# A change to a kernel

A Trainium2 kernel in raw Bass. Each change is traced through the code before it is run; then its result is given, and at the end why.

## The inputs

From the reference program:

~~~python
kernel_name = 'mk_seq_postln_d1_jaxref_r4_ce4fcf'
_drawn_inputs = setup_inputs
def setup_inputs(seed: int=0):
    np.random.seed(seed)
    _w = jnp.asarray
    def _L0_attn_setup():
        import jax, jax.numpy as jnp
        import numpy as np
        B, N, D = (2, 512, 256)
        H, FD, HD = (16, 16, 64)
        ENC = 128
        EPS = 1e-12
        RD = 4.0
        RRD = 2.0
        R2 = float(np.sqrt(2.0))
        def taylor_exp(x):
            x2 = (x[..., :, None] * x[..., None, :]).reshape(*x.shape[:-1], FD * FD) / R2
            return jnp.concatenate([jnp.ones_like(x[..., :1]), x / RRD, x2 / RD], axis=-1)
        key = jax.random.key(seed)
        ks = jax.random.split(key, 7)
        s = 1.0 / np.sqrt(D)
        x = jax.random.normal(ks[0], (B, N, D), dtype=jnp.float32)
        Wq = jax.random.normal(ks[1], (H * FD, D), dtype=jnp.float32) * s
        Wk = jax.random.normal(ks[2], (H * FD, D), dtype=jnp.float32) * s
        Wv = jax.random.normal(ks[3], (H * HD, D), dtype=jnp.float32) * s
        Wk_enc = jax.random.normal(ks[4], (H * FD, D), dtype=jnp.float32) * s
        Wv_enc = jax.random.normal(ks[5], (H * HD, D), dtype=jnp.float32) * s
        Wout = jax.random.normal(ks[6], (D, H * HD), dtype=jnp.float32) * s
        return {'x': x, 'Wq': Wq, 'Wk': Wk, 'Wv': Wv, 'Wk_enc': Wk_enc, 'Wv_enc': Wv_enc, 'Wout': Wout}
    _L0_attn_in = _L0_attn_setup()
    def _L0_ffn_setup():
        import jax, jax.numpy as jnp
        import numpy as np
        E, H, I = (8, 256, 1024)
        B, S = (4, 512)
        key = jax.random.key(seed)
        k0, k1, k2, k3 = jax.random.split(key, 4)
        s = 0.02
        return {'hidden_states': jax.random.normal(k0, (B, S, H), dtype=jnp.float32), 'w1': jax.random.normal(k1, (E, H, I), dtype=jnp.float32) * s, 'b1': jnp.zeros((E, I), dtype=jnp.float32), 'w2': jax.random.normal(k2, (E, I, H), dtype=jnp.float32) * s, 'b2': jnp.zeros((E, H), dtype=jnp.float32), 'wr': jax.random.normal(k3, (H, E), dtype=jnp.float32) * s, 'br': jnp.zeros((E,), dtype=jnp.float32)}
    _L0_ffn_in = _L0_ffn_setup()
    _d = {'L0_attn_x': _L0_attn_in['x'], 'L0_attn_Wq': _L0_attn_in['Wq'], 'L0_attn_Wk': _L0_attn_in['Wk'], 'L0_attn_Wv': _L0_attn_in['Wv'], 'L0_attn_Wk_enc': _L0_attn_in['Wk_enc'], 'L0_attn_Wv_enc': _L0_attn_in['Wv_enc'], 'L0_attn_Wout': _L0_attn_in['Wout'], 'L0_ffn_w1': _L0_ffn_in['w1'], 'L0_ffn_b1': _L0_ffn_in['b1'], 'L0_ffn_w2': _L0_ffn_in['w2'], 'L0_ffn_b2': _L0_ffn_in['b2'], 'L0_ffn_wr': _L0_ffn_in['wr'], 'L0_ffn_br': _L0_ffn_in['br']}
    _x0 = _d['L0_attn_x']
    _d['L0_attn_x'] = jax.random.normal(jax.random.fold_in(jax.random.key(seed), 1), (8, 512, 256), dtype=_x0.dtype)
    del _x0
    return _d
def setup_inputs(seed=0):
    import zlib
    import numpy as np
    out = dict(_drawn_inputs(seed))
    spreads = {'L0_ffn_b1': (0.0, 0.409), 'L0_ffn_b2': (0.0, 0.1), 'L0_ffn_br': (0.0, 0.1)}
    factors = {}
    for name, (base, spread) in spreads.items():
        noise = np.random.default_rng([zlib.crc32(name.encode()), seed]).standard_normal(out[name].shape)
        drawn = base * np.exp(spread * noise) if base else spread * noise
        out[name] = jnp.asarray(drawn.astype(out[name].dtype))
    for name, factor in factors.items():
        out[name] = (out[name] * factor).astype(out[name].dtype)
    return out
~~~

## The kernel

This version passes the check below. Parts that the changes do not touch are left out, as marked.

~~~python
from contextlib import ExitStack
import numpy as np
import concourse.bass as bass
from concourse import mybir
F32 = mybir.dt.float32
F32R = mybir.dt.float32r
BF16 = mybir.dt.bfloat16
I32 = mybir.dt.int32
ALU = mybir.AluOpType
ACT = mybir.ActivationFunctionType
AX = mybir.AxisListType
P = 128
B, N, D = 8, 512, 256
H, FD, HD = 16, 16, 64
NT = N // P
KD = D // P
PAIRS = H // 2
PM = 4
NK = N + P
E, I = 8, 1024
TOK = B * N
TT = TOK // P
IC = I // P
SLOTS = TT + E - 1
CQ = float(1.0 / (4.0 * np.sqrt(2.0)))
HALF_ROOT = float(np.sqrt(0.5))
EPS_Z, EPS_LN = 1e-12, 1e-5
SKIP = 2 * TOK
UNITS, GAPS, WIDTH = 4, 32, 1792
UNIT_BLOCKS = [[(NT, 0, 0)], [(0, 0, 0)], [(3, 384, 0), (1, 128, 128)], [(2, 256, 0)]]
UNIT_AT, UNIT_COLS = [0, 512, 1024, 1536], [512, 512, 512, 256]
FIXED, FIXES = [0, 2, 4, 6], 6
RING, ATT, INV = 4, 14, 4
V_LATE_AT = {0: 0, 1: 1, 2: 2, 3: 3, 5: 4}
QK_AT = {10: 0, 12: 1, 14: 2, 25: 3, 27: 4}
OUT_AT = {15: 0, 17: 1, 19: 2, 21: 3}
V_EARLY_AT = {16: 0, 18: 1, 20: 2, 22: 3, 24: 4}
TURN_AT, ROUTER_AT = {26: 0, 28: 1}, 30
XH_GAP, XL_GAP = 6, 7
NORM_AT = {4: 0, 5: 1, 6: 2, 8: 3, 9: 4, 10: 5, 12: 6, 13: 7}
INVERT_GAP, MOMENTS_GAP, CENTRE_GAP, RSTD_GAP = 1, 22, 24, 23
COPY_UNIT, DEN_UNIT = 0, 3
QH = N // 2
def piece_numbers():
    order = []
    for b in range(B):
        for g in range(GAPS):
# ... lines 48 to 61 left out
PIECE_NO = piece_numbers()
def attention_and_experts(nc, xT_in, x_in, wqk_in, wv_in, wo_in, w1_in, b1_in, w2_in, b2_in, wr_in, br_in, out):
    ybuf = nc.dram_tensor("attention_rows", [TOK + 1, D], F32).ap()
    inv_rows = nc.dram_tensor("inv_rows", [H, N], F32).ap()
    k_rows = nc.dram_tensor("k_rows", [2, H, 4, FD, NK], F32).ap()
    q_rows = nc.dram_tensor("q_rows", [2, H, 4, FD, N], F32).ap()
    with ExitStack() as ctx:
        def sem(name):
            return ctx.enter_context(nc.semaphore(name))
        logits = ctx.enter_context(nc.sbuf_tensor("logits", [P, TT, E], F32))
        ident = ctx.enter_context(nc.sbuf_tensor("ident", [P, P], F32))
        tables = (
            ctx.enter_context(nc.sbuf_tensor("falling", [P, E], F32)),
            ctx.enter_context(nc.sbuf_tensor("tile_starts", [P, TT], F32)),
            ctx.enter_context(nc.sbuf_tensor("count128", [P, P], F32)),
            ctx.enter_context(nc.sbuf_tensor("before", [P, P], BF16)),
            ctx.enter_context(nc.sbuf_tensor("ones", [P, P], BF16)),
            ctx.enter_context(nc.sbuf_tensor("ones32", [P, TT], F32)),
        )
        attention(nc, sem, xT_in, x_in, wqk_in, wv_in, wo_in, wr_in, br_in, ybuf, inv_rows, k_rows, q_rows,
                  logits, ident, tables)
        experts(nc, sem, w1_in, b1_in, w2_in, b2_in, ybuf, logits, ident, tables, out)
def attention(nc, sem, xT_in, x_in, wqk_in, wv_in, wo_in, wr_in, br_in, ybuf, inv_rows, k_rows, q_rows,
              logits, ident, tables):
    falling, tile_starts, count128, before, ones, ones32 = tables
    with ExitStack() as ctx:
        def sb(name, shape, dt=F32):
            return ctx.enter_context(nc.sbuf_tensor(name, shape, dt))
        def ps(name, shape):
            return ctx.enter_context(nc.psum_tensor(name, shape, F32))
# ... lines 92 to 96 left out
        xT = sb("xT", [P, KD, N])
# ... lines 98 to 105 left out
        att = sb("att", [P, ATT, N])
        den_sb = sb("den_sb", [P, QH])
        inv = sb("inv", [P, INV, N])
        y = sb("y", [P, NT, D])
        yT = sb("yT", [P, NT * KD, P])
        mask = sb("mask", [P, 2 * P])
        onehot = sb("onehot", [P, 63])
# ... lines 113 to 128 left out
        x_split = sem("x_split")
# ... lines 130 to 136 left out
        normalised = sem("normalised")
        piece_full, piece_read = sem("piece_full"), sem("piece_read")
        qk_hi = sem("qk_hi")
        enc_ready = sem("enc_ready")
        first_full, first_low, first_copied = sem("first_full"), sem("first_low"), sem("first_copied")
        paired, picked, spread, out_full, out_read = (sem(n) for n in ("paired", "picked", "spread", "out_full",
                                                                       "out_read"))
        y_step, rstd_step, y_ready = sem("y_step"), sem("rstd_step"), sem("y_ready")
        y_stored = sem("y_stored")
        STEPS = 2 * NT
# ... lines 147 to 153 left out
        def nth(b, kind, i):
            return PIECE_NO[b, kind, i]
        block = ctx.enter_context(nc.Block())
        @block.sync
        def _(sp):
            def load_x(b):
                if b > 0:
                    sp.wait_ge(x_split, 2 * b)
                sp.dma_start(xT[:, :, :], xT_in[b]).then_inc(xT_loaded, 16)
            def load_rows(b):
                if b > 0:
                    sp.wait_ge(y_stored, 16 * b)
                    sp.wait_ge(piece_full, nth(b - 1, "turn", 1) + 1)
                sp.dma_start(y[:, :, :], x_in[b]).then_inc(y_loaded, 16)
            def send(b, m):
                if b >= 2:
                    for r in range(RING // 2):
                        sp.wait_ge(op_ready[r], 64 * (b - 1))
                heads = slice(8 * m, 8 * m + 8)
                def low_made(i):
                    if b == 0:
                        sp.wait_ge(first_low, i + 1)
                    else:
                        sp.wait_ge(piece_read, nth(b, "qk", i) + 1)
                sp.wait_ge(qk_hi, 5 * b + 3 * m + 1)
                for c in (0, 3):
                    sp.dma_start(q_rows[b % 2, heads, c, :, :], qh[:, m, :].bitcast(F32)).then_inc(kq_sent, 16)
                low_made(3 * m)
                for c in (1, 2):
                    sp.dma_start(q_rows[b % 2, heads, c, :, :], ql[:, m, :].bitcast(F32)).then_inc(kq_sent, 16)
                sp.wait_ge(qk_hi, 5 * b + (3, 5)[m])
                for c in (0, 2):
                    sp.dma_start(k_rows[b % 2, heads, c, :, :], kh[:, m, :].bitcast(F32)).then_inc(kq_sent, 16)
                low_made((2, 4)[m])
                for c in (1, 3):
                    sp.dma_start(k_rows[b % 2, heads, c, :, :], kl[:, m, :].bitcast(F32)).then_inc(kq_sent, 16)
            def gather(b, g):
                n = b * PAIRS // 2 + g
                sp.wait_ge(kq_sent, 128 * (2 * b + g // 2 + 1))
                if n >= RING // 2:
                    sp.wait_ge(scored, UNITS * 2 * (n - RING // 2 + 1))
                at, heads = n * 2 % RING, slice(4 * g, 4 * g + 4)
                sp.dma_start(kop[:, at:at + 2, :].bitcast(F32),
                             k_rows[b % 2, heads].rearrange("(p s) c i n -> (s c i) p n", p=2))\
                    .then_inc(op_ready[n % 2], 16)
                sp.dma_start(qop[:, at:at + 2, :].bitcast(F32),
                             q_rows[b % 2, heads].rearrange("(p s) c i n -> (s c i) p n", p=2))\
                    .then_inc(op_ready[n % 2], 16)
# ... lines 202 to 221 left out
            def store_rows(b):
                sp.wait_ge(y_ready, NT * (b + 1))
                sp.dma_start(ybuf[1:TOK + 1, :].rearrange("(b t p) d -> b p t d", p=P, t=NT)[b],
                             y[:, :, :]).then_inc(y_stored, 16)
            load_x(0)
            for n in range(7):
                src = wqk_in[:, n, :] if n < 3 else wv_in[:, n - 3, :]
                sp.dma_start(staged(n), src).then_inc(w_loaded[n], 16)
# ... lines 230 to 238 left out
            for b in range(B):
# ... lines 240 to 247 left out
                if b > 0:
                    for g in range(2, PAIRS // 2):
                        load_inverse(b - 1, g)
                gather(b, 3)
                if b + 1 < B:
                    send(b + 1, 0)
                    gather(b + 1, 0)
                if b > 0:
                    store_rows(b - 1)
                if b + 1 < B:
                    send(b + 1, 1)
                    gather(b + 1, 1)
                if b > 0:
                    load_rows(b)
            store_rows(B - 1)
            sp.wait_ge(y_stored, 16 * B)
        @block.gpsimd
        def _(pool):
            pool.memset(den_sb[:, :], 0.0).then_inc(zeroed, 1)
            pool.memset(ident[:, :], 0.0).then_inc(filled, 1)
# ... lines 268 to 328 left out
        def _(act):
# ... lines 330 to 336 left out
            def add_half(n):
                act.wait_ge(squared, UNITS * n + 1)
                act.activation(w[:, n % 2, :, 0:N], w[:, n % 2, :, 0:N], ACT.Identity, bias=0.5).then_inc(enc_ready, 1)
# ... lines 340 to 353 left out
                bank = first_bank[i] if b == 0 else piece[:, :]
                src = bank[:, 0:2 * P].rearrange("p (m n) -> p m n", m=2) if i == 2 else bank
                act.activation(dst, src, ACT.Copy, scale=CQ if i in (0, 3) else 1.0).then_inc(qk_hi, 1)
            def split_x_high(b):
                act.wait_ge(xT_loaded, 16 * (b + 1))
                act.wait_ge(piece_full, nth(b - 1, "v", 9) + 1)
                act.activation(xh[:, :, :], xT[:, :, :], ACT.Copy).then_inc(x_split, 1)
            def copy_turned(b, k):
                act.wait_ge(piece_full, nth(b, "turn", k) + 1)
                bank = osum[1] if b == B - 1 and k == 1 else piece
                act.activation(yT[:, 4 * k:4 * k + 4, :], bank[:, :].rearrange("p (t n) -> p t n", n=P),
                               ACT.Copy).then_inc(piece_read, 1)
            def copy_att(n):
                act.wait_ge(weighed, UNITS * (n + 1))
                if n == 0:
                    act.wait_ge(w_split, 22)
                if n >= ATT:
                    act.wait_ge(piece_full, nth((n - ATT) // PAIRS, "out", NT - 1) + 1)
                act.activation(att[:, n % ATT, :], osum[n % 2][:, :], ACT.Copy).then_inc(att_copied, 1)
# ... lines 373 to 389 left out
            for b in range(B):
# ... lines 391 to 405 left out
                            add_half(b * PAIRS + p + 1)
                    if u == COPY_UNIT and b * PAIRS + p > 0:
                        copy_att(b * PAIRS + p - 1)
                copy_den(b)
            copy_att(B * PAIRS - 1)
            copy_turned(B - 1, 0)
            copy_turned(B - 1, 1)
        @block.vector
        def _(dve):
# ... lines 415 to 427 left out
            def split_x_low(b):
                dve.wait_ge(xT_loaded, 16 * (b + 1))
                dve.wait_ge(x_split, 2 * b + 1)
                dve.tensor_tensor(xl[:, :, :], xT[:, :, :], xh[:, :, :].bitcast(F32), ALU.subtract).then_inc(x_split, 1)
            def low_qk(b, i):
                dve.wait_ge(qk_hi, 5 * b + i + 1)
                hi = (qh[:, 0, :], kh[:, 0, 0:N], kh[:, :, N:NK], qh[:, 1, :], kh[:, 1, 0:N])[i]
                dst = (ql[:, 0, :], kl[:, 0, 0:N], kl[:, :, N:NK], ql[:, 1, :], kl[:, 1, 0:N])[i]
# ... lines 436 to 448 left out
            def invert(b):
                dve.wait_ge(den_copied, b + 1)
                dve.reciprocal(den_sb[:, :], den_sb[:, :]).then_inc(inverted, 1)
# ... lines 452 to 475 left out
            def residual(b, t):
                dve.wait_ge(piece_full, nth(b, "out", t) + 1)
                dve.wait_ge(y_loaded, 16 * (b + 1))
                dve.tensor_tensor(y[:, t, :], piece[:, 0:D], y[:, t, :], ALU.add).then_inc(piece_read, 1)
                dve.wait_ge(piece_read, nth(b, "out", t) + 1)
                dve.bn_stats(stats[:, t, :], y[:, t, :]).then_inc(y_step, 1)
# ... lines 482 to 514 left out
            for b in range(B):
                for g in range(GAPS):
# ... lines 517 to 524 left out
                        finish_weights(n, u)
                    if b + 1 < B and g == XL_GAP:
                        split_x_low(b + 1)
                    if b > 0 and g == INVERT_GAP:
                        invert(b - 1)
                    if b > 0 and g in NORM_AT:
                        normalise((b - 1) * PAIRS + NORM_AT[g])
# ... lines 532 to 619 left out
            def turn_rows(b, k):
                bank = osum[1] if b == B - 1 and k == 1 else piece
                if bank is piece:
                    take_piece(b, "turn", k)
                else:
                    pe.wait_ge(att_copied, B * PAIRS)
                if k == 0:
                    pe.wait_ge(y_ready, NT * (b + 1))
                for n in range(4):
                    t, c = 2 * k + n // KD, n % KD
                    last = pe.transpose(bank[:, n * P:n * P + P], y[:, t, c * P:c * P + P], ident[:, :])
                last.then_inc(piece_full, 1)
# ... lines 632 to 719 left out
            turn_rows(B - 1, 0)
            turn_rows(B - 1, 1)
            router(B - 1)
def experts(nc, sem, w1_in, b1_in, w2_in, b2_in, ybuf, logits, ident, tables, out):
    with ExitStack() as ctx:
        def sb(name, shape, dt=F32):
            return ctx.enter_context(nc.sbuf_tensor(name, shape, dt))
        def ps(name, shape):
            return ctx.enter_context(nc.psum_tensor(name, shape, F32))
        w1 = sb("w1", [P, E, KD, I])
        w2 = sb("w2", [P, E, IC, D])
        b1 = sb("b1", [P, E * IC])
        b2 = sb("b2", [P, E * D])
        row_index = sb("row_index", [P, SLOTS], I32)
        out_index = sb("out_index", [P, SLOTS], I32)
        gates = sb("gates", [P, SLOTS])
        expert_of = sb("expert_of", [P, SLOTS], I32)
        w_seq = sem("expert_weights")
        table_loaded = sem("table_loaded")
        w_sem = [sem("expert_loaded0"), sem("expert_loaded1")]
        routed = sem("routed")
        with ExitStack() as inner:
            route(nc, inner, sem, w_seq, table_loaded, w_sem, routed, w1, w2, b1, b2, w1_in, w2_in, b1_in, b2_in,
                  logits, tables, row_index, out_index, gates, expert_of)
        run_experts(nc, ctx, sem, w_seq, w1, w2, b1, b2, row_index, out_index, gates, expert_of,
                    ybuf, ident, out, w_sem, w1_in, w2_in)
EVEN = SLOTS + SLOTS % 2
CODED = 8
LOADED_EARLY = 2
def load_expert(sp, e, w1, w2, w1_in, w2_in, w_sem):
    sp.dma_start(w1[:, e, :, :], w1_in[:, e, :, :]).then_inc(w_sem[e % 2], 16)
    sp.dma_start(w2[:, e, :, :], w2_in[:, e, :, :]).then_inc(w_sem[e % 2], 16)
def route(nc, ctx, sem, w_seq, table_loaded, w_sem, routed, w1, w2, b1, b2, w1_in, w2_in, b1_in, b2_in,
          logits, tables, row_index, out_index, gates, expert_of):
    falling, tile_starts, count128, before, ones, ones32 = tables
    def sb(name, shape, dt=F32):
        return ctx.enter_context(nc.sbuf_tensor(name, shape, dt))
    def ps(name, shape):
        return ctx.enter_context(nc.psum_tensor(name, shape, F32))
# ... lines 759 to 770 left out
    last_slot = sb("last_slot", [P, E])
    first_row = sb("first_row", [P, E])
    place = sb("place", [P, TT, E])
# ... lines 774 to 778 left out
    row_f = sb("row_f", [P, TT])
    in_slot = sb("in_slot", [P, TT, EVEN])
    carried = sb("carried", [P, TT, 3, EVEN], F32R)
    in_row = sb("in_row", [P, TT, P], F32R)
    passed = sb("passed", [P, SLOTS, E - 1])
    expert_f = sb("expert_f", [P, SLOTS])
    index_f = sb("index_f", [P, SLOTS])
# ... lines 786 to 797 left out
    def _(sp):
        sp.dma_start(b1[:, :], b1_in).then_inc(table_loaded, 16)
        sp.dma_start(b2[:, :], b2_in.partition_broadcast(P)).then_inc(table_loaded, 16)
        for e in range(LOADED_EARLY):
            load_expert(sp, e, w1, w2, w1_in, w2_in, w_sem)
        sp.wait_ge(table_loaded, 32)
    @block.gpsimd
    def _(pool):
        pool.iota(token1[:, :], [[P, TT]], base=1, channel_multiplier=1,
                  allow_small_or_imprecise_dtypes=True).then_inc(made, 1)
    @block.scalar
    def _(act):
        act.wait_ge(exp_in, 1)
        act.activation(gate[:, :], second[:, :], ACT.Exp).then_inc(exp_out, 1)
    @block.tensor
    def _(pe):
        pe.wait_ge(counted, 1)
        flat = hot[:, :, :].rearrange("p t e -> p (t e)")
        pe.matmul(ranks[:, :], before[:, :], flat, start=True, stop=True)
        pe.matmul(totals[:, :], ones[:, :], flat, start=True, stop=True).then_inc(counted, 1)
        for t in range(TT):
            if t % (TT // CODED) == 0:
                pe.wait_ge(placed, t // (TT // CODED) + 1)
            last = pe.matmul(found[:, :], in_row[:, t, :], carried[:, t, :, :].rearrange("p a s -> p (a s)"),
                             start=(t == 0), stop=(t == TT - 1))
        last.then_inc(found_all, 1)
    @block.vector
    def _(dve):
        n = [0]
        def after(op):
            n[0] += 1
            op.then_inc(step, 1)
            dve.wait_ge(step, n[0])
# ... lines 831 to 888 left out
                                last_slot[:, 0:E - 1].unsqueeze(1).to_broadcast([P, SLOTS, E - 1]), ALU.is_ge))
        after(dve.tensor_reduce(expert_f[:, :], passed[:, :, :], AX.X, ALU.add))
        after(dve.tensor_copy(expert_of[:, :], expert_f[:, :]))
        dve.wait_ge(found_all, 1)
        after(dve.tensor_copy(row_index[:, :], found[:, 0:SLOTS]))
        after(dve.tensor_copy(gates[:, :], found[:, EVEN:EVEN + SLOTS]))
        after(dve.tensor_tensor(gates[:, :], gates[:, :], found[:, 2 * EVEN:2 * EVEN + SLOTS], ALU.add))
        after(dve.tensor_scalar(empty[:, :], found[:, 0:SLOTS], 0.0, float(SKIP + 1), ALU.is_equal, ALU.mult))
        after(dve.scalar_tensor_tensor(index_f[:, :], found[:, 0:SLOTS], -1.0, empty[:, :], ALU.add, ALU.add))
        after(dve.tensor_copy(out_index[:, :], index_f[:, :]))
        dve.sem_inc(routed, 1)
def run_experts(nc, ctx, sem, w_seq, w1, w2, b1, b2, row_index, out_index, gates, expert_of,
                ybuf, ident, out, w_sem, w1_in, w2_in):
    RING = 4
    UNROLL = 4
    PEELED = 3
    def sb(name, shape, dt=F32):
        return ctx.enter_context(nc.sbuf_tensor(name, shape, dt))
    def ps(name, shape):
        return ctx.enter_context(nc.psum_tensor(name, shape, F32))
    rows = sb("rows", [P, RING, D])
    rows_col = sb("rows_col", [P, RING], I32)
    out_col = sb("out_col", [P, 2], I32)
    rowsT = sb("rowsT", [P, 2, KD, P])
    inner = sb("inner", [P, 2, I])
    active = sb("active", [P, 2, IC, P])
    result = sb("result", [P, 2, D])
    centred = sb("centred", [P, 2, D])
    final = sb("final", [P, 2, D])
# ... lines 918 to 922 left out
    turned = ps("turned", [P, KD * P])
    up = ps("up", [P, I])
    upT = ps("upT", [P, I])
    down = [ps("down0", [P, D]), ps("down1", [P, D])]
    gathered = [sem(f"gathered{i}") for i in range(RING)]
    indexed, ready_consts = sem("indexed"), sem("loop_consts")
    turned_full, rowsT_ready = sem("turned_full"), sem("rowsT_ready")
    up_full, inner_ready = sem("up_full"), sem("inner_ready")
    upT_full, active_ready = sem("upT_full"), sem("active_ready")
    down_full, down_read = sem("down_full"), sem("down_read")
    norm_step, final_step = sem("norm_step"), sem("final_step")
    scattered = [sem("scattered0"), sem("scattered1")]
    passed, dve_passed = sem("loop_passed"), sem("loop_dve_passed")
    NORM = 4
    FINAL = 4
    def steps(eng, body):
        for s in range(PEELED):
            body(s, s)
        loops = (SLOTS - PEELED - 1) // UNROLL
        with eng.Fori(0, loops) as i:
            for j in range(UNROLL):
                body(i * UNROLL + (PEELED + j), PEELED + j)
        for s in range(PEELED + loops * UNROLL, SLOTS):
            body(s, s)
    def expert(eng, s):
        return eng.value_load(expert_of[0:1, bass.ds(s, 1)], min_val=0, max_val=E - 1)
    block = ctx.enter_context(nc.Block())
    @block.sync
    def _(sp):
        for e in range(LOADED_EARLY, E):
            load_expert(sp, e, w1, w2, w1_in, w2_in, w_sem)
            sp.wait_ge(w_sem[(e - 1) % 2], 32 * ((e - 1) // 2 + 1))
            if e - 1 == LOADED_EARLY - 1:
                sp.sem_inc(w_seq, LOADED_EARLY)
            else:
                sp.sem_inc(w_seq, 1)
        sp.wait_ge(w_sem[(E - 1) % 2], 32 * ((E - 1) // 2 + 1))
        sp.sem_inc(w_seq, 1)
    @block.gpsimd
    def _(pool):
        pool.memset(eps[:, :], EPS_LN).then_inc(ready_consts, 1)
        pool.memset(minus_half[:, :], -0.5).then_inc(ready_consts, 1)
        pool.wait_ge(ready_consts, 2)
        def gather(s, k):
            pool.tensor_copy(rows_col[:, k % RING:k % RING + 1], row_index[:, bass.ds(s, 1)]).then_inc(indexed, 1)
            pool.wait_ge(indexed, s + 1)
            pool.sem_inc(passed, 1)
            pool.indirect_dma_start(rows[:, k % RING, :], None, ybuf[:, :],
                                    bass.IndirectOffsetOnAxis(ap=rows_col[:, k % RING:k % RING + 1], axis=0))\
                .then_inc(gathered[k % RING], 16)
        def finish(s, k):
            p = k % 2
            if not (isinstance(s, int) and s < 2):
                pool.wait_ge(scattered[p], (s - p) * 8)
                pool.sem_inc(passed, 1)
            pool.tensor_copy(out_col[:, p:p + 1], out_index[:, bass.ds(s, 1)]).then_inc(final_step, 1)
            pool.wait_ge(norm_step, s * NORM + NORM)
            pool.tensor_tensor(rs[:, p:p + 1], mv[:, p, 1:2], eps[:, :], ALU.add).then_inc(final_step, 1)
            pool.wait_ge(final_step, s * FINAL + 2)
            pool.tensor_tensor(rs[:, p:p + 1], rs[:, p:p + 1], minus_half[:, :], ALU.pow).then_inc(final_step, 1)
            pool.wait_ge(final_step, s * FINAL + 3)
            pool.tensor_tensor(final[:, p, :], centred[:, p, :], rs[:, p:p + 1].to_broadcast([P, D]),
                               ALU.mult).then_inc(final_step, 1)
            pool.wait_ge(final_step, s * FINAL + 4)
            pool.sem_inc(passed, 1)
            pool.indirect_dma_start(out, bass.IndirectOffsetOnAxis(ap=out_col[:, p:p + 1], axis=0), final[:, p, :],
                                    None, bounds_check=TOK - 1, oob_is_err=False).then_inc(scattered[p], 16)
        for s in range(3):
            gather(s, s)
        finish(0, 0)
        gather(3, 3)
        with pool.Fori(0, (SLOTS - 7) // UNROLL) as i:
            for j in range(UNROLL):
                gather(i * UNROLL + (4 + j), 4 + j)
                finish(i * UNROLL + (1 + j), 1 + j)
        for s in range(SLOTS - 6, SLOTS):
            if s + 3 < SLOTS:
                gather(s + 3, s + 3)
            finish(s, s)
        for p in range(2):
            pool.wait_ge(scattered[p], 16 * ((SLOTS + 1 - p) // 2))
    @block.scalar
    def _(act):
        def turn(s, k):
            act.wait_ge(turned_full, s + 1)
            if not (isinstance(s, int) and s < 2):
                act.wait_ge(up_full, s - 1)
            act.activation(rowsT[:, k % 2, :, :], turned[:, :].rearrange("p (k n) -> p k n", k=KD),
                           ACT.Copy).then_inc(rowsT_ready, 1)
        def body(s, k):
            if not (isinstance(s, int) and s == SLOTS - 1):
                turn(s + 1, k + 1)
            e = expert(act, s)
            act.wait_ge(upT_full, s + 1)
            if not (isinstance(s, int) and s < 2):
                act.wait_ge(down_full, s - 1)
            for c in range(IC):
                act.activation(active[:, k % 2, c, :], upT[:, c * P:(c + 1) * P], ACT.Gelu,
                               bias=b1[:, bass.ds(e * IC + c, 1)]).then_inc(active_ready, 1)
        turn(0, 0)
        steps(act, body)
    @block.vector
    def _(dve):
        def residual(s, k):
            p = k % 2
            e = expert(dve, s)
            dve.wait_ge(down_full, s + 1)
            if not (isinstance(s, int) and s < 2):
                dve.wait_ge(final_step, s * FINAL - FINAL)
            dve.tensor_tensor(result[:, p, :], down[p][:, :], b2[:, bass.ds(e * D, D)], ALU.add).then_inc(down_read, 1)
            dve.wait_ge(down_read, s + 1)
            dve.scalar_tensor_tensor(result[:, p, :], result[:, p, :], gates[:, bass.ds(s, 1)], rows[:, k % RING, :],
                                     ALU.mult, ALU.add).then_inc(norm_step, 1)
            dve.wait_ge(norm_step, s * NORM + 1)
            dve.bn_stats(stats[:, p, :], result[:, p, :]).then_inc(norm_step, 1)
            dve.wait_ge(norm_step, s * NORM + 2)
            dve.sem_inc(dve_passed, 1)
            dve.bn_aggr(mv[:, p, :], stats[:, p, :]).then_inc(norm_step, 1)
            dve.wait_ge(norm_step, s * NORM + 3)
            dve.tensor_scalar(centred[:, p, :], result[:, p, :], mv[:, p, 0:1], None,
                              ALU.subtract).then_inc(norm_step, 1)
        def body(s, k):
            dve.wait_ge(up_full, s + 1)
            if not (isinstance(s, int) and s < 2):
                dve.wait_ge(upT_full, s - 1)
            dve.tensor_copy(inner[:, k % 2, :], up[:, :]).then_inc(inner_ready, 1)
            if not (isinstance(s, int) and s == 0):
                residual(s - 1, k - 1)
        steps(dve, body)
        residual(SLOTS - 1, SLOTS - 1)
    @block.tensor
    def _(pe):
        def turn(s, k):
            pe.wait_ge(gathered[k % RING], (s - k % RING) * (16 // RING) + 16)
            if not (isinstance(s, int) and s == 0):
                pe.wait_ge(rowsT_ready, s)
            for c in range(KD):
                last = pe.transpose(turned[:, c * P:(c + 1) * P], rows[:, k % RING, c * P:(c + 1) * P], ident[:, :])
            last.then_inc(turned_full, 1)
        def second(s, k):
            e = expert(pe, s)
            pe.wait_ge(active_ready, s * IC + IC)
            if not (isinstance(s, int) and s < 2):
                pe.wait_ge(down_read, s - 1)
            for c in range(IC):
                last = pe.matmul(down[k % 2][:, :], active[:, k % 2, c, :], w2[:, bass.ds(e, 1), c, :].rearrange(
                    "p o d -> p (o d)"), start=(c == 0), stop=(c == IC - 1))
            last.then_inc(down_full, 1)
        def body(s, k):
            e = expert(pe, s)
            pe.wait_ge(w_seq, e + 1)
            pe.wait_ge(rowsT_ready, s + 1)
            if not (isinstance(s, int) and s == 0):
                pe.wait_ge(inner_ready, s)
            for h in range(I // 512):
                for c in range(KD):
                    last = pe.matmul(up[:, h * 512:(h + 1) * 512], rowsT[:, k % 2, c, :],
                                     w1[:, bass.ds(e, 1), c, h * 512:(h + 1) * 512].rearrange("p o d -> p (o d)"),
                                     start=(c == 0), stop=(c == KD - 1))
            last.then_inc(up_full, 1)
            if not (isinstance(s, int) and s == SLOTS - 1):
                turn(s + 1, k + 1)
            if not (isinstance(s, int) and s == 0):
                second(s - 1, k - 1)
            pe.wait_ge(inner_ready, s + 1)
            if not (isinstance(s, int) and s == 0):
                pe.wait_ge(active_ready, s * IC)
            for c in range(IC):
                last = pe.transpose(upT[:, c * P:(c + 1) * P], inner[:, k % 2, c * P:(c + 1) * P], ident[:, :])
            last.then_inc(upT_full, 1)
        turn(0, 0)
        steps(pe, body)
        second(SLOTS - 1, SLOTS - 1)
_OUT = (B, N, D)
def kernel(**inputs):
# ... lines 1098 to 1121 left out
    args = [nc.dram_tensor(k, v.shape, mybir.dt.from_np(v.dtype), kind="ExternalInput").ap() for k, v in arrays.items()]
    out = nc.dram_tensor("out", _OUT, F32, kind="ExternalOutput").ap()
# ... lines 1124 to 1127 left out
~~~

## The check

Each version is built for the chip and then run in the instruction-level simulator with its race detector on. The run must end, and the outputs must be finite and agree with the reference within bounds. A version can fail by a data race, a semaphore race, a deadlock, NaN or inf, wrong values, a read of memory that it has not written, or a refusal by the build. The simulator fills memory that was never written with NaN and refuses most reads of bytes that still belong to an earlier tile. The race detector takes semaphore waits and drains, with what follows from them, as order. Queue order serves between TensorE's matmuls and transposes, except in the row-tile case below; on another engine it does not order a compute instruction's write after an earlier compute instruction's read, whatever the distance. It also counts as data races, when nothing orders them, two engines on one PSUM bank and 32-partition quadrant, reads included; two matmuls from different row tiles of one tiling mode into one bank and quadrant; and two Pool instructions in which different Q7 cores both read or both write the same 16 partitions, the cores being counted from each operand's start partition. A wait on an engine's compute instruction covers its earlier compute instructions. Most reads of SBUF or PSUM bytes last written under another tensor's name are refused, padding included.

## Change 1, to the kernel above

~~~diff
--- before.py
+++ after.py
@@ -30,7 +30,7 @@
 UNIT_BLOCKS = [[(NT, 0, 0)], [(0, 0, 0)], [(3, 384, 0), (1, 128, 128)], [(2, 256, 0)]]
 UNIT_AT, UNIT_COLS = [0, 512, 1024, 1536], [512, 512, 512, 256]
 FIXED, FIXES = [0, 2, 4, 6], 6
-RING, ATT, INV = 4, 14, 4
+RING, ATT, INV = 4, 13, 4
 V_LATE_AT = {0: 0, 1: 1, 2: 2, 3: 3, 5: 4}
 QK_AT = {10: 0, 12: 1, 14: 2, 25: 3, 27: 4}
 OUT_AT = {15: 0, 17: 1, 19: 2, 21: 3}
@@ -41,6 +41,10 @@
 INVERT_GAP, MOMENTS_GAP, CENTRE_GAP, RSTD_GAP = 1, 22, 24, 23
 COPY_UNIT, DEN_UNIT = 0, 3
 QH = N // 2
+PIECES, PW = 8, 512
+HI_AT = {10: 0, 13: 1, 16: 2, 19: 3, 22: 4, 25: 5, 27: 6, 29: 7}
+LO_AT = {11: 0, 14: 1, 17: 2, 20: 3, 23: 4, 26: 5, 28: 6, 30: 7}
+KEPT = 5
 def piece_numbers():
     order = []
     for b in range(B):
@@ -65,6 +69,7 @@
     inv_rows = nc.dram_tensor("inv_rows", [H, N], F32).ap()
     k_rows = nc.dram_tensor("k_rows", [2, H, 4, FD, NK], F32).ap()
     q_rows = nc.dram_tensor("q_rows", [2, H, 4, FD, N], F32).ap()
+    w_parts = nc.dram_tensor("w_parts", [E, P, 2, PIECES, PW], F32).ap()
     with ExitStack() as ctx:
         def sem(name):
             return ctx.enter_context(nc.semaphore(name))
@@ -79,10 +84,10 @@
             ctx.enter_context(nc.sbuf_tensor("ones32", [P, TT], F32)),
         )
         attention(nc, sem, xT_in, x_in, wqk_in, wv_in, wo_in, wr_in, br_in, ybuf, inv_rows, k_rows, q_rows,
-                  logits, ident, tables)
-        experts(nc, sem, w1_in, b1_in, w2_in, b2_in, ybuf, logits, ident, tables, out)
+                  w1_in, w2_in, w_parts, logits, ident, tables)
+        experts(nc, sem, w_parts, b1_in, b2_in, ybuf, logits, ident, tables, out)
 def attention(nc, sem, xT_in, x_in, wqk_in, wv_in, wo_in, wr_in, br_in, ybuf, inv_rows, k_rows, q_rows,
-              logits, ident, tables):
+              w1_in, w2_in, w_parts, logits, ident, tables):
     falling, tile_starts, count128, before, ones, ones32 = tables
     with ExitStack() as ctx:
         def sb(name, shape, dt=F32):
@@ -106,6 +111,7 @@
         att = sb("att", [P, ATT, N])
         den_sb = sb("den_sb", [P, QH])
         inv = sb("inv", [P, INV, N])
+        part_h = sb("part_h", [P, PW], F32R)
         y = sb("y", [P, NT, D])
         yT = sb("yT", [P, NT * KD, P])
         mask = sb("mask", [P, 2 * P])
@@ -137,6 +143,9 @@
         normalised = sem("normalised")
         piece_full, piece_read = sem("piece_full"), sem("piece_read")
         qk_hi = sem("qk_hi")
+        part_in = [sem("part_in0"), sem("part_in1")]
+        part_high, part_low = sem("part_high"), sem("part_low")
+        high_out, low_out = sem("high_out"), [sem("low_out0"), sem("low_out1")]
         enc_ready = sem("enc_ready")
         first_full, first_low, first_copied = sem("first_full"), sem("first_low"), sem("first_copied")
         paired, picked, spread, out_full, out_read = (sem(n) for n in ("paired", "picked", "spread", "out_full",
@@ -159,6 +168,9 @@
             def load_x(b):
                 if b > 0:
                     sp.wait_ge(x_split, 2 * b)
+                if b > 1:
+                    for r in range(2):
+                        sp.wait_ge(low_out[r], 16 * (b - 1) * PIECES // 2)
                 sp.dma_start(xT[:, :, :], xT_in[b]).then_inc(xT_loaded, 16)
             def load_rows(b):
                 if b > 0:
@@ -223,6 +235,23 @@
                 sp.wait_ge(y_ready, NT * (b + 1))
                 sp.dma_start(ybuf[1:TOK + 1, :].rearrange("(b t p) d -> b p t d", p=P, t=NT)[b],
                              y[:, :, :]).then_inc(y_stored, 16)
+            def load_part(b, j):
+                n = b * PIECES + j
+                if j < 2:
+                    sp.wait_ge(x_split, 2 * min(b + 2, B))
+                    if b == B - 1:
+                        sp.wait_ge(low_out[j], 16 * n // 2)
+                else:
+                    sp.wait_ge(low_out[j % 2], 16 * (n // 2))
+                src = w1_in[:, b, j // 2, PW * (j % 2):PW * (j % 2) + PW] if j < 4 else \
+                    w2_in[:, b, 2 * j - 8:2 * j - 6, :].rearrange("p c d -> p (c d)")
+                sp.dma_start(xT[:, j % 2, :], src).then_inc(part_in[j % 2], 16)
+            def store_part(b, j):
+                n = b * PIECES + j
+                sp.wait_ge(part_high, n + 1)
+                sp.dma_start(w_parts[b, :, 0, j, :], part_h[:, :].bitcast(F32)).then_inc(high_out, 16)
+                sp.wait_ge(part_low, n + 1)
+                sp.dma_start(w_parts[b, :, 1, j, :], xT[:, j % 2, :]).then_inc(low_out[j % 2], 16)
             load_x(0)
             for n in range(7):
                 src = wqk_in[:, n, :] if n < 3 else wv_in[:, n - 3, :]
@@ -248,19 +277,40 @@
                 if b > 0:
                     for g in range(2, PAIRS // 2):
                         load_inverse(b - 1, g)
+                load_part(b, 0)
+                load_part(b, 1)
                 gather(b, 3)
+                store_part(b, 0)
+                load_part(b, 2)
+                store_part(b, 1)
                 if b + 1 < B:
                     send(b + 1, 0)
+                load_part(b, 3)
+                store_part(b, 2)
+                load_part(b, 4)
+                if b + 1 < B:
                     gather(b + 1, 0)
+                store_part(b, 3)
+                load_part(b, 5)
+                store_part(b, 4)
+                load_part(b, 6)
                 if b > 0:
                     store_rows(b - 1)
+                store_part(b, 5)
+                load_part(b, 7)
                 if b + 1 < B:
                     send(b + 1, 1)
+                store_part(b, 6)
+                if b + 1 < B:
                     gather(b + 1, 1)
+                store_part(b, 7)
                 if b > 0:
                     load_rows(b)
             store_rows(B - 1)
             sp.wait_ge(y_stored, 16 * B)
+            sp.wait_ge(high_out, 16 * E * PIECES)
+            for r in range(2):
+                sp.wait_ge(low_out[r], 16 * E * PIECES // 2)
         @block.gpsimd
         def _(pool):
             pool.memset(den_sb[:, :], 0.0).then_inc(zeroed, 1)
@@ -354,6 +404,13 @@
                 bank = first_bank[i] if b == 0 else piece[:, :]
                 src = bank[:, 0:2 * P].rearrange("p (m n) -> p m n", m=2) if i == 2 else bank
                 act.activation(dst, src, ACT.Copy, scale=CQ if i in (0, 3) else 1.0).then_inc(qk_hi, 1)
+            def part_high_of(b, j):
+                n = b * PIECES + j
+                act.wait_ge(part_in[j % 2], 16 * (n // 2 + 1))
+                if n > 0:
+                    act.wait_ge(high_out, 16 * n)
+                    act.wait_ge(part_low, n)
+                act.activation(part_h[:, :], xT[:, j % 2, :], ACT.Copy).then_inc(part_high, 1)
             def split_x_high(b):
                 act.wait_ge(xT_loaded, 16 * (b + 1))
                 act.wait_ge(piece_full, nth(b - 1, "v", 9) + 1)
@@ -406,6 +463,8 @@
                             add_half(b * PAIRS + p + 1)
                     if u == COPY_UNIT and b * PAIRS + p > 0:
                         copy_att(b * PAIRS + p - 1)
+                    if g in HI_AT:
+                        part_high_of(b, HI_AT[g])
                 copy_den(b)
             copy_att(B * PAIRS - 1)
             copy_turned(B - 1, 0)
@@ -429,6 +488,10 @@
                 dve.wait_ge(xT_loaded, 16 * (b + 1))
                 dve.wait_ge(x_split, 2 * b + 1)
                 dve.tensor_tensor(xl[:, :, :], xT[:, :, :], xh[:, :, :].bitcast(F32), ALU.subtract).then_inc(x_split, 1)
+            def part_low_of(b, j):
+                dve.wait_ge(part_high, b * PIECES + j + 1)
+                dve.tensor_tensor(xT[:, j % 2, :].bitcast(F32R), xT[:, j % 2, :], part_h[:, :].bitcast(F32),
+                                  ALU.subtract).then_inc(part_low, 1)
             def low_qk(b, i):
                 dve.wait_ge(qk_hi, 5 * b + i + 1)
                 hi = (qh[:, 0, :], kh[:, 0, 0:N], kh[:, :, N:NK], qh[:, 1, :], kh[:, 1, 0:N])[i]
@@ -525,6 +588,8 @@
                         finish_weights(n, u)
                     if b + 1 < B and g == XL_GAP:
                         split_x_low(b + 1)
+                    if g in LO_AT:
+                        part_low_of(b, LO_AT[g])
                     if b > 0 and g == INVERT_GAP:
                         invert(b - 1)
                     if b > 0 and g in NORM_AT:
@@ -720,37 +785,41 @@
             turn_rows(B - 1, 0)
             turn_rows(B - 1, 1)
             router(B - 1)
-def experts(nc, sem, w1_in, b1_in, w2_in, b2_in, ybuf, logits, ident, tables, out):
+def experts(nc, sem, w_parts, b1_in, b2_in, ybuf, logits, ident, tables, out):
     with ExitStack() as ctx:
         def sb(name, shape, dt=F32):
             return ctx.enter_context(nc.sbuf_tensor(name, shape, dt))
         def ps(name, shape):
             return ctx.enter_context(nc.psum_tensor(name, shape, F32))
-        w1 = sb("w1", [P, E, KD, I])
-        w2 = sb("w2", [P, E, IC, D])
+        kept = sb("kept", [P, KEPT, 2, PIECES * PW], F32R)
         b1 = sb("b1", [P, E * IC])
         b2 = sb("b2", [P, E * D])
         row_index = sb("row_index", [P, SLOTS], I32)
         out_index = sb("out_index", [P, SLOTS], I32)
         gates = sb("gates", [P, SLOTS])
         expert_of = sb("expert_of", [P, SLOTS], I32)
+        place_of = sb("place_of", [P, SLOTS], I32)
+        slots_to = sb("slots_to", [P, E], I32)
         w_seq = sem("expert_weights")
         table_loaded = sem("table_loaded")
         w_sem = [sem("expert_loaded0"), sem("expert_loaded1")]
         routed = sem("routed")
         with ExitStack() as inner:
-            route(nc, inner, sem, w_seq, table_loaded, w_sem, routed, w1, w2, b1, b2, w1_in, w2_in, b1_in, b2_in,
-                  logits, tables, row_index, out_index, gates, expert_of)
-        run_experts(nc, ctx, sem, w_seq, w1, w2, b1, b2, row_index, out_index, gates, expert_of,
-                    ybuf, ident, out, w_sem, w1_in, w2_in)
+            route(nc, inner, sem, w_seq, table_loaded, w_sem, routed, kept, b1, b2, w_parts, b1_in, b2_in,
+                  logits, tables, row_index, out_index, gates, expert_of, place_of, slots_to)
+        run_experts(nc, ctx, sem, w_seq, kept, b1, b2, row_index, out_index, gates, expert_of, place_of, slots_to,
+                    ybuf, ident, out, w_sem, w_parts)
 EVEN = SLOTS + SLOTS % 2
 CODED = 8
 LOADED_EARLY = 2
-def load_expert(sp, e, w1, w2, w1_in, w2_in, w_sem):
-    sp.dma_start(w1[:, e, :, :], w1_in[:, e, :, :]).then_inc(w_sem[e % 2], 16)
-    sp.dma_start(w2[:, e, :, :], w2_in[:, e, :, :]).then_inc(w_sem[e % 2], 16)
-def route(nc, ctx, sem, w_seq, table_loaded, w_sem, routed, w1, w2, b1, b2, w1_in, w2_in, b1_in, b2_in,
-          logits, tables, row_index, out_index, gates, expert_of):
+def load_expert(sp, e, kept, w_parts, w_sem):
+    half = PIECES * PW // 2
+    for c in range(2):
+        sp.dma_start(kept[:, e % KEPT, :, c * half:c * half + half].bitcast(F32),
+                     w_parts[e, :, :, c * PIECES // 2:(c + 1) * PIECES // 2, :].rearrange("p a j n -> p a (j n)"))\
+            .then_inc(w_sem[e % 2], 16)
+def route(nc, ctx, sem, w_seq, table_loaded, w_sem, routed, kept, b1, b2, w_parts, b1_in, b2_in,
+          logits, tables, row_index, out_index, gates, expert_of, place_of, slots_to):
     falling, tile_starts, count128, before, ones, ones32 = tables
     def sb(name, shape, dt=F32):
         return ctx.enter_context(nc.sbuf_tensor(name, shape, dt))
@@ -779,7 +848,7 @@
     row_f = sb("row_f", [P, TT])
     in_slot = sb("in_slot", [P, TT, EVEN])
     carried = sb("carried", [P, TT, 3, EVEN], F32R)
-    in_row = sb("in_row", [P, TT, P], F32R)
+    in_row = kept[:, KEPT - 1, 0, :].rearrange("p (t n) -> p t n", n=P)
     passed = sb("passed", [P, SLOTS, E - 1])
     expert_f = sb("expert_f", [P, SLOTS])
     index_f = sb("index_f", [P, SLOTS])
@@ -799,7 +868,7 @@
         sp.dma_start(b1[:, :], b1_in).then_inc(table_loaded, 16)
         sp.dma_start(b2[:, :], b2_in.partition_broadcast(P)).then_inc(table_loaded, 16)
         for e in range(LOADED_EARLY):
-            load_expert(sp, e, w1, w2, w1_in, w2_in, w_sem)
+            load_expert(sp, e, kept, w_parts, w_sem)
         sp.wait_ge(table_loaded, 32)
     @block.gpsimd
     def _(pool):
@@ -889,6 +958,10 @@
                                 last_slot[:, 0:E - 1].unsqueeze(1).to_broadcast([P, SLOTS, E - 1]), ALU.is_ge))
         after(dve.tensor_reduce(expert_f[:, :], passed[:, :, :], AX.X, ALU.add))
         after(dve.tensor_copy(expert_of[:, :], expert_f[:, :]))
+        after(dve.tensor_scalar(index_f[:, :], expert_f[:, :], float(KEPT), float(-KEPT), ALU.is_ge, ALU.mult))
+        after(dve.tensor_tensor(index_f[:, :], index_f[:, :], expert_f[:, :], ALU.add))
+        after(dve.tensor_copy(place_of[:, :], index_f[:, :]))
+        after(dve.tensor_copy(slots_to[:, :], last_slot[:, :]))
         dve.wait_ge(found_all, 1)
         after(dve.tensor_copy(row_index[:, :], found[:, 0:SLOTS]))
         after(dve.tensor_copy(gates[:, :], found[:, EVEN:EVEN + SLOTS]))
@@ -897,8 +970,8 @@
         after(dve.scalar_tensor_tensor(index_f[:, :], found[:, 0:SLOTS], -1.0, empty[:, :], ALU.add, ALU.add))
         after(dve.tensor_copy(out_index[:, :], index_f[:, :]))
         dve.sem_inc(routed, 1)
-def run_experts(nc, ctx, sem, w_seq, w1, w2, b1, b2, row_index, out_index, gates, expert_of,
-                ybuf, ident, out, w_sem, w1_in, w2_in):
+def run_experts(nc, ctx, sem, w_seq, kept, b1, b2, row_index, out_index, gates, expert_of, place_of, slots_to,
+                ybuf, ident, out, w_sem, w_parts):
     RING = 4
     UNROLL = 4
     PEELED = 3
@@ -909,9 +982,10 @@
     rows = sb("rows", [P, RING, D])
     rows_col = sb("rows_col", [P, RING], I32)
     out_col = sb("out_col", [P, 2], I32)
-    rowsT = sb("rowsT", [P, 2, KD, P])
+    rowsT_h, rowsT_l = sb("rowsT_h", [P, 2, KD, P], F32R), sb("rowsT_l", [P, 2, KD, P], F32R)
     inner = sb("inner", [P, 2, I])
-    active = sb("active", [P, 2, IC, P])
+    active = sb("active", [P, IC, P])
+    active_h, active_l = sb("active_h", [P, IC, P], F32R), sb("active_l", [P, IC, P], F32R)
     result = sb("result", [P, 2, D])
     centred = sb("centred", [P, 2, D])
     final = sb("final", [P, 2, D])
@@ -929,6 +1003,7 @@
     turned_full, rowsT_ready = sem("turned_full"), sem("rowsT_ready")
     up_full, inner_ready = sem("up_full"), sem("inner_ready")
     upT_full, active_ready = sem("upT_full"), sem("active_ready")
+    rows_high, active_made, active_high = sem("rows_high"), sem("active_made"), sem("active_high")
     down_full, down_read = sem("down_full"), sem("down_read")
     norm_step, final_step = sem("norm_step"), sem("final_step")
     scattered = [sem("scattered0"), sem("scattered1")]
@@ -950,7 +1025,10 @@
     @block.sync
     def _(sp):
         for e in range(LOADED_EARLY, E):
-            load_expert(sp, e, w1, w2, w1_in, w2_in, w_sem)
+            if e >= KEPT:
+                done = sp.value_load(slots_to[0:1, e - KEPT:e - KEPT + 1], min_val=1, max_val=SLOTS)
+                sp.wait_ge(down_full, done)
+            load_expert(sp, e, kept, w_parts, w_sem)
             sp.wait_ge(w_sem[(e - 1) % 2], 32 * ((e - 1) // 2 + 1))
             if e - 1 == LOADED_EARLY - 1:
                 sp.sem_inc(w_seq, LOADED_EARLY)
@@ -1004,21 +1082,28 @@
     @block.scalar
     def _(act):
         def turn(s, k):
+            e = expert(act, s)
+            act.wait_ge(w_seq, e + 1)
             act.wait_ge(turned_full, s + 1)
             if not (isinstance(s, int) and s < 2):
                 act.wait_ge(up_full, s - 1)
-            act.activation(rowsT[:, k % 2, :, :], turned[:, :].rearrange("p (k n) -> p k n", k=KD),
-                           ACT.Copy).then_inc(rowsT_ready, 1)
+            act.activation(rowsT_h[:, k % 2, :, :], turned[:, :].rearrange("p (k n) -> p k n", k=KD),
+                           ACT.Copy).then_inc(rows_high, 1)
         def body(s, k):
             if not (isinstance(s, int) and s == SLOTS - 1):
                 turn(s + 1, k + 1)
             e = expert(act, s)
             act.wait_ge(upT_full, s + 1)
-            if not (isinstance(s, int) and s < 2):
-                act.wait_ge(down_full, s - 1)
-            for c in range(IC):
-                act.activation(active[:, k % 2, c, :], upT[:, c * P:(c + 1) * P], ACT.Gelu,
-                               bias=b1[:, bass.ds(e * IC + c, 1)]).then_inc(active_ready, 1)
+            if not (isinstance(s, int) and s == 0):
+                act.wait_ge(active_ready, s * 2)
+            for half in range(2):
+                for c in range(half * IC // 2, (half + 1) * IC // 2):
+                    last = act.activation(active[:, c, :], upT[:, c * P:(c + 1) * P], ACT.Gelu,
+                                          bias=b1[:, bass.ds(e * IC + c, 1)])
+                last.then_inc(active_made, 1)
+                act.wait_ge(active_made, s * 2 + half + 1)
+                cs = slice(half * IC // 2, (half + 1) * IC // 2)
+                act.activation(active_h[:, cs, :], active[:, cs, :], ACT.Copy).then_inc(active_high, 1)
         turn(0, 0)
         steps(act, body)
     @block.vector
@@ -1041,13 +1126,25 @@
             dve.wait_ge(norm_step, s * NORM + 3)
             dve.tensor_scalar(centred[:, p, :], result[:, p, :], mv[:, p, 0:1], None,
                               ALU.subtract).then_inc(norm_step, 1)
+        def rows_low(s, k):
+            dve.wait_ge(rows_high, s + 1)
+            dve.tensor_tensor(rowsT_l[:, k % 2, :, :], turned[:, :].rearrange("p (k n) -> p k n", k=KD),
+                              rowsT_h[:, k % 2, :, :].bitcast(F32), ALU.subtract).then_inc(rowsT_ready, 1)
         def body(s, k):
             dve.wait_ge(up_full, s + 1)
             if not (isinstance(s, int) and s < 2):
                 dve.wait_ge(upT_full, s - 1)
             dve.tensor_copy(inner[:, k % 2, :], up[:, :]).then_inc(inner_ready, 1)
+            if not (isinstance(s, int) and s == SLOTS - 1):
+                rows_low(s + 1, k + 1)
             if not (isinstance(s, int) and s == 0):
                 residual(s - 1, k - 1)
+            for half in range(2):
+                cs = slice(half * IC // 2, (half + 1) * IC // 2)
+                dve.wait_ge(active_high, s * 2 + half + 1)
+                dve.tensor_tensor(active_l[:, cs, :], active[:, cs, :], active_h[:, cs, :].bitcast(F32),
+                                  ALU.subtract).then_inc(active_ready, 1)
+        rows_low(0, 0)
         steps(dve, body)
         residual(SLOTS - 1, SLOTS - 1)
     @block.tensor
@@ -1059,34 +1156,38 @@
             for c in range(KD):
                 last = pe.transpose(turned[:, c * P:(c + 1) * P], rows[:, k % RING, c * P:(c + 1) * P], ident[:, :])
             last.then_inc(turned_full, 1)
+        def place(s):
+            return pe.value_load(place_of[0:1, bass.ds(s, 1)], min_val=0, max_val=KEPT - 1)
+        def weights(r, part, at, cols):
+            return kept[:, bass.ds(r, 1), part, at:at + cols].rearrange("p o n -> p (o n)")
         def second(s, k):
-            e = expert(pe, s)
-            pe.wait_ge(active_ready, s * IC + IC)
+            r = place(s)
             if not (isinstance(s, int) and s < 2):
                 pe.wait_ge(down_read, s - 1)
             for c in range(IC):
-                last = pe.matmul(down[k % 2][:, :], active[:, k % 2, c, :], w2[:, bass.ds(e, 1), c, :].rearrange(
-                    "p o d -> p (o d)"), start=(c == 0), stop=(c == IC - 1))
+                if c % (IC // 2) == 0:
+                    pe.wait_ge(active_ready, s * 2 + 2 * c // IC + 1)
+                for n, (a, part) in enumerate(((active_h, 0), (active_h, 1), (active_l, 0))):
+                    last = pe.matmul(down[k % 2][:, :], a[:, c, :], weights(r, part, KD * I + c * D, D),
+                                     start=(c == 0 and n == 0), stop=(c == IC - 1 and n == 2))
             last.then_inc(down_full, 1)
         def body(s, k):
-            e = expert(pe, s)
-            pe.wait_ge(w_seq, e + 1)
+            r = place(s)
             pe.wait_ge(rowsT_ready, s + 1)
             if not (isinstance(s, int) and s == 0):
                 pe.wait_ge(inner_ready, s)
             for h in range(I // 512):
-                for c in range(KD):
-                    last = pe.matmul(up[:, h * 512:(h + 1) * 512], rowsT[:, k % 2, c, :],
-                                     w1[:, bass.ds(e, 1), c, h * 512:(h + 1) * 512].rearrange("p o d -> p (o d)"),
-                                     start=(c == 0), stop=(c == KD - 1))
+                for n, (a, part) in enumerate(((rowsT_h, 0), (rowsT_h, 1), (rowsT_l, 0))):
+                    for c in range(KD):
+                        last = pe.matmul(up[:, h * 512:(h + 1) * 512], a[:, k % 2, c, :],
+                                         weights(r, part, c * I + h * 512, 512), start=(n == 0 and c == 0),
+                                         stop=(n == 2 and c == KD - 1))
             last.then_inc(up_full, 1)
             if not (isinstance(s, int) and s == SLOTS - 1):
                 turn(s + 1, k + 1)
             if not (isinstance(s, int) and s == 0):
                 second(s - 1, k - 1)
             pe.wait_ge(inner_ready, s + 1)
-            if not (isinstance(s, int) and s == 0):
-                pe.wait_ge(active_ready, s * IC)
             for c in range(IC):
                 last = pe.transpose(upT[:, c * P:(c + 1) * P], inner[:, k % 2, c * P:(c + 1) * P], ident[:, :])
             last.then_inc(upT_full, 1)
~~~

### Trace

1. The diff in order.
   - Constants: `ATT` 14 to 13; new `PIECES`, `PW`, `HI_AT`, `LO_AT`, `KEPT`; new DRAM `w_parts`.
   - Attention: new SBUF `part_h`; semaphores `part_in`, `part_high`, `part_low`, `high_out`, `low_out`.
   - SP: `load_x` gains `low_out` waits. `load_part`/`store_part` stage weights through the two halves of `xT`, and are interleaved with gathers and sends.
   - ACT `part_high_of` and DVE `part_low_of` run at set gaps.
   - Experts: `w1`/`w2` become `kept` (five places, high and low). `in_row` is a view of place 4. New `place_of` and `slots_to`.
   - SP waits on `down_full` before it reloads a place.
   - The row and activation operands are split into F32R high and low. `active` becomes single-buffered, and the `w_seq` wait moves from PE to ACT.

2. `ATT` 13. `copy_att(13)` rewrites slot 0, last used by pair 0. It waits for block 0's `"out"` piece 3, made at gap 21 of block 1, while the copy stands at gap 24. `copy_att(21)` overwrites pair 8 and waits for block 1, since (21-13)//8 = 1. Both waits point backwards in time. `normalise` and `weigh` are left out.

3. Layout of the pieces. Pieces 0 to 3 are `w1_in[:, b, j // 2, ...]` at offset 512j, which matches `c * I + h * 512`. Pieces 4 to 7 hold two 256-wide rows of `w2_in`, from offset 2048, which matches `KD * I + c * D`. `load_expert` moves [P, 2, 2048] twice, so 32 per expert on `w_sem` as before. Shapes agree.

4. Does a piece load overwrite an `xT` half still in use? For j >= 2 the wait is `16 * (n // 2)`: n = 2 needs 16 and n = 3 needs 16, the first store of each half. For j < 2 and b < 7, `x_split` at 2(b+2) says block b+1's x has been split. That x was loaded by `load_x(b + 1)`, which for b >= 1 waits for `16 * b * PIECES // 2` = 64b on each half, all pieces of blocks 0 to b-1. At b = 0 nothing came earlier. No overwrite.

5. Producers and consumers of a piece. ACT waits for `part_in`, then `high_out` at 16n and `part_low` at n, before it rewrites `part_h`. DVE waits for `part_high` at n+1. The stores wait for `part_high` and `part_low`. Successive increments of each DMA semaphore are separated by those waits, so no count mixes two transfers in flight, the hazard that the Trainium skill's DMA page warns of.

6. Can the SP order stall in a middle block? Piece 0 is loaded after gap 7's split, ahead of ACT gap 10. `gather(b, 3)` waits on scores of earlier pairs, then `store_part(b, 0)` feeds ACT gap 13. Pieces 3 and 4 are loaded after `send(b + 1, 0)` and before `gather(b + 1, 0)`; piece 7 precedes `send(b + 1, 1)`. The exact gaps of `high_qk` and `scores` are left out; the printed order shows no cycle.

7. The last block takes a separate branch: `if b == B - 1: sp.wait_ge(low_out[j], 16 * n // 2)`. There is no `load_x(8)`, so this wait must cover block 6's stores. For j = 0, n = 56 and the value is 896 // 2 = 448. Half 0 has had pieces 0, 2, ..., 54: 28 stores, 448. It passes.
   For j = 1, n = 57, and `16 * n // 2` binds as (16 * 57) // 2 = 912 // 2 = 456. Half 1 has had pieces 1, 3, ..., 55: 28 stores of 16, which is 448. Does anything else raise `low_out[1]`? The only increment is in `store_part`, and the next for that half is `store_part(7, 1)`.

8. That store stands later in the SP program than `load_part(7, 1)`, and it needs `part_low` at 58, hence `part_high` at 58, hence `part_in[1]` at 16 * 29, which only `load_part(7, 1)` produces. So SP waits for 456 while the count stops at 448. The other branch, with its parentheses, would have given 448. SP never reaches `gather(7, 3)`, and ACT stops at gap 13 at the latest. This holds on every schedule.

9. Could the build refuse first? Bytes per partition in `run_experts`: `kept` 5 * 2 * 4096 * 4 = 163840; `b1` 256; `b2` 8192; five index tables 780; `slots_to` 32; outer tables 1024 + 512 + 32 + 128 + 512 + 256 + 256 + 128 = 2848. That makes 175948. Added: `rows` 4096, `rowsT_h`/`rowsT_l` 4096, `inner` 8192, the three `active` buffers 12288, and `result`, `centred`, `final` 6144, which is 34816. The sum is 210764, plus small columns of some hundred bytes. The Trainium skill's SBUF page gives about 208 KiB usable, 212992, so about 2 KiB remain. `route` gives up 16 KiB, since `in_row` is now a view of `kept`; its other tensors are partly left out, so that total cannot be formed.

10. Operands. The matmuls pair F32R with F32R, and `kept` is filled through `.bitcast(F32)`, from values that ACT and DVE wrote as F32R. `rows_low` has one PSUM input, `turned`, and one in SBUF: legal.

11. Single-buffered `active_h`. Does ACT at slot s overwrite what `second(s - 1)` reads? ACT waits for `upT_full` at s+1; PE issues those transposes after `second(s - 1)`, and by the skill's TensorE page matmuls complete in program order. The removed `active_ready` wait before the transposes is covered by `second(s - 1)`, whose second half waits for 2s. The bank `turned` goes ACT, then DVE by `rows_high`, then PE by `rowsT_ready`. These close.

12. Place reuse. Expert 5 goes to place 0 after `down_full` reaches `slots_to[0]`, and `second` of those slots follows their up matmuls. Releasing expert 4 needs expert 0 finished, not the reverse. `in_row` in place 4 is read in `route`, whose DVE waits for `found_all`; expert 4 is loaded only in the next block.

13. The expert half holds on the printed lines. The one certain fault is 456 against 448 in the last attention block, met before the expert phase begins. The forecast is a hang, with SP stuck in `load_part(7, 1)`.

Verdict before the run: it deadlocks (chance of passing: 3 in 100).

### Result

The version deadlocked.

~~~text
DeadlockException: Deadlock detected!
simulate(): machine quiescent with 14 timeline(s) still parked — deadlock:
  Core 0: SP waits for an instruction of its own.
  The program has branches, so an instruction said to be still to come may never run.
  Core 0: SP is stuck at I-958 (DMACopy, kernel.py:248): low_out1 (Sem141) is 448 and must be >= 456. SP I-972 (DMACopy, kernel.py:254) would add 16, but comes 8 instructions after this wait, on the same engine; 3 more instructions would add to it.
  Core 0: ACT is stuck at I-3136 (EventSemaphore, just before kernel.py:413): part_in1 (Sem136) is 448 and must be >= 464. SP I-958 (DMACopy, kernel.py:248) would add 16, but SP is stuck at it; 3 more instructions would add to it.
  Core 0: P
~~~

## Trying a fix

Step 7 found it. SP's line is `load_part(7, 1)`, where `low_out1` has 448 and the wait asks 456; I-972 is step 8's `store_part(7, 1)`. ACT's 448 against 464 is `part_in1`, piece 57, downstream. The repair tried here halves `n` before multiplying, as the `else` branch does.

~~~diff
--- before.py
+++ after.py
@@ -241,5 +241,5 @@
                     sp.wait_ge(x_split, 2 * min(b + 2, B))
                     if b == B - 1:
-                        sp.wait_ge(low_out[j], 16 * n // 2)
+                        sp.wait_ge(low_out[j], 16 * (n // 2))
                 else:
                     sp.wait_ge(low_out[j % 2], 16 * (n // 2))
~~~

With `16 * (n // 2)` both halves ask for 448, exactly the 28 stores made through block 6, so `load_part(7, 1)` proceeds and still waits for the last read of its half. The other `low_out` counts are multiples of 16 and need no change. No bytes are added. The risk is the expert phase, which this run never reached: `slots_to`, `place_of` and the split operands. Their printed waits close, which outweighs the left-out lines. Chance of passing: 86 in 100.

The patched version passed the check.

The run confirms the cause: with 448 asked of each half, SP passes `load_part(7, 1)`, and the expert phase, which the failing run never reached, completes and agrees with the reference. The patched version was not run on a chip. The patch cures the fault: the wait still covers all 28 earlier stores of its half. It gives up no part of the change.

## Why change 1 failed

The deciding rule comes from the code: a wait passes only if the increments that can arrive without its passing reach its count, and an increment by an instruction later in the waiting engine's own program cannot. Before the change no such wait existed: on the printed lines `xT` was refilled only by `load_x`, which waited for `x_split` alone.

A chip would hang too (not run): the 28 stores issued before the wait add 16 each, and the next store stands behind the wait on the same engine.

The trace in hindsight. The forecast was right, and steps 7 and 8 decided it. The space doubt of step 9 is settled as far as the check goes: the build went through, since the program ran, and `route`'s unprinted total did fit. Step 6 rested partly on left-out gaps of `high_qk` and `scores`; the patched version, which differs only in the one wait, shows no cycle there in the simulator.

To carry over. When a change adds a semaphore wait, compare its count with the increments that can arrive without that wait passing. Where the count comes from an integer division over alternating buffers, evaluate it at an odd index with Python's precedence. Special branches for the last block need their own count.
